# A change to a kernel

A Trainium2 kernel in raw Bass. Each change is traced through the code before it is run; then its result is given, and at the end why.

## The inputs

From the reference program:

~~~python
kernel_name = 'mk_adaln_d1_jaxref_r8_69dcf3'
~~~

The reference program's inputs, by name, type and shape:

~~~text
L0_attn_x: float32 [8, 512, 128]
L0_attn_Wq: float32 [128, 128]
L0_attn_Wk: float32 [128, 128]
L0_attn_Wv: float32 [128, 128]
L0_attn_Wo: float32 [128, 128]
L0_attn_Wg1: float32 [128, 8]
L0_attn_Wg2: float32 [8, 128]
L0_attn_ln_w: float32 [128]
L0_attn_ln_b: float32 [128]
L0_ffn_ln1_w: float32 [128]
L0_ffn_ln1_b: float32 [128]
L0_ffn_w_qkv: float32 [128, 384]
L0_ffn_w_proj: float32 [128, 128]
L0_ffn_ln2_w: float32 [128]
L0_ffn_ln2_b: float32 [128]
L0_ffn_gate_w: float32 [128, 8]
L0_ffn_gate_b: float32 [8]
L0_ffn_w1: float32 [8, 128, 512]
L0_ffn_w2: float32 [8, 512, 128]
L0_c: float32 [8, 128]
L0_wmod: float32 [128, 768]
~~~

## The kernel

This version passes the check below. Parts that the changes do not touch are left out, as marked.

~~~python
from contextlib import ExitStack
import numpy as np
import concourse.bass as bass
from concourse import mybir
F32 = mybir.dt.float32
F32R = mybir.dt.float32r
ALU = mybir.AluOpType
ACT = mybir.ActivationFunctionType
AX = mybir.AxisListType.X
P = 128
HEADS = 16
HD = P // HEADS
E = 8
LN_X, LN_ATTN, LN_X1, LN_H, LN_X2 = range(5)
LNS = 5
STEPS = 73
EPS = 1e-5
HG = 4
HJ = HEADS // HG
QR = 32
TABLE = {}
_at = 0
for _name, _n in (("ident", P), ("causal", P), ("blockdiag", P), ("head_mask", HEADS), ("cos", 4 * HD),
                  ("sin", 4 * HD), ("k_sel", 3), ("q_sel", 3), ("quad_mask", HJ), ("rank", E)):
    TABLE[_name] = (_at, _n)
    _at += _n
TABLE_COLS = _at
def constants(tokens):
    t = np.zeros((P, TABLE_COLS), np.float32)
    def put(name, values):
        a, n = TABLE[name]
        t[:, a:a + n] = np.asarray(values, np.float32).reshape(P, n)
# ... lines 33 to 45 left out
    put("q_sel", np.stack([np.choose(block, [1, -1, 1, 0]), np.choose(block, [0, 1, 0, 0]), 0 * p], -1))
    put("quad_mask", p[:, None] // QR == np.arange(HJ)[None, :])
    put("rank", np.broadcast_to(np.arange(E) - E, (P, E)))
    return t
def build(nc, a, out, scratch):
    B, S, D = a["x"].shape
    NT = S // P
    HID = a["w1"].shape[2]
    HT = HID // P
    NQ = HG * HJ * NT
    SCALE = float(1.0 / np.sqrt(HD))
    assert D == P and S == 512 and HT == 4 and NT == 4
    with ExitStack() as ctx:
        def sb(name, shape, dt=F32):
            return ctx.enter_context(nc.sbuf_tensor(name, shape, dt))
        def sem(name):
            return ctx.enter_context(nc.semaphore(name))
        table = sb("table", [P, TABLE_COLS])
        def const(name):
            s, n = TABLE[name]
            return table[:, s:s + n]
        ident = const("ident")
# ... lines 68 to 73 left out
        proj_w = sb("proj_w", [P, P])
        router_w = sb("router_w", [P, E])
        router_b = sb("router_b", [P, E])
        w1 = sb("w1", [P, E, HID])
        w2 = sb("w2", [P, E, HT, P])
        ln_cols = sb("ln_cols", [P, 6])
        minus_half = sb("minus_half", [P, NT])
        cT = sb("cT", [P, B])
        cth = sb("cth", [P, B])
        mod = sb("mod", [B, 6 * P])
# ... lines 84 to 90 left out
        norm = sb("norm", [P, NT, P])
        h = sb("h", [P, NT, P])
        hT = sb("hT", [P, S])
# ... lines 94 to 97 left out
        qT = sb("qT", [P, S])
        kT = sb("kT", [P, S])
        exps = sb("exps", [P, 3, HJ, 2, S])
        last_slot = exps[:, 2].rearrange("p b c d -> p (b c d)")
        scores_m = last_slot[:, 0:16 * P].rearrange("p (a h n) -> p a h n", a=2, h=8)
        tanh_qk, silu_qk = (last_slot[:, a:a + 2 * P * NT].rearrange("p (t n) -> p t n", t=NT)
                            for a in (16 * P, 16 * P + 2 * P * NT))
        acc = last_slot[:, 0:NT * P].rearrange("p (t n) -> p t n", t=NT)
        q_blocks = exps[:, :, :, :, :].rearrange("p a b c d -> p (a b c d)")[:, 0:NT * HEADS * P]\
            .rearrange("p (c h n) -> p c h n", c=NT, h=HEADS)
        state = sb("state", [P, 3, P])
        x1 = sb("x1", [P, NT, P])
        vones = sb("vones", [P, NT, HEADS, QR])
# ... lines 111 to 117 left out
        yT = sb("yT", [P, HG, S])
        recip = sb("recip", [P, NT, HEADS])
        logits = sb("logits", [P, NT, E])
        best = sb("best", [P, NT])
        onehot = sb("onehot", [P, NT, E])
        gelu = exps[:, 0:2].rearrange("p a b c d -> p a (b c d)")[:, :, 0:HT * S]\
            .rearrange("p a (t n) -> p a t n", t=HT)
        y_out = sb("y_out", [P, NT, P])
        bank = ctx.enter_context(nc.psum_tensor("bank", [P, 8, S], F32))
        loaded = sem("loaded")
        prepared = sem("prepared")
        silu_c = sem("silu_c")
        mod_mm = sem("mod_mm")
        mod_step = sem("mod_step")
        mod_ready = sem("mod_ready")
        mod_stored = sem("mod_stored")
        x_landed = sem("x_landed")
        mod_landed = sem("mod_landed")
        dve_step = sem("dve_step")
# ... lines 137 to 162 left out
        x1_ready = sem("x1_ready")
# ... lines 164 to 179 left out
        y_transposed = sem("y_transposed")
        y_ready = sem("y_ready")
        logits_mm = sem("logits_mm")
        up_mm = sem("up_mm")
        gelu_ready = sem("gelu_ready")
        down_mm = sem("down_mm")
        picked = sem("picked")
        y_final = sem("y_final")
        stored = sem("stored")
        N_FIRST, N_LOADS = 16, 17
        U = NQ // 2
        LAG_S2 = 16 + 8
        LAG_PV = 12
        block = ctx.enter_context(nc.Block())
        @block.sync
        def _(sp):
            def load(dst, src):
                sp.dma_start(dst, src).then_inc(loaded, 16)
            load(table[:, :], a["table"])
            load(cT[:, :], a["cT"])
            load(w1[:, 0:2, :].rearrange("p e n -> p (e n)")[:, 0:6 * P], a["wmod"])
            for n, name in enumerate(("Wq", "Wk", "Wv")):
                load(attn_w[:, n * P:(n + 1) * P], a[name])
            load(gate1_w[:, :], a["Wg1"])
            load(gate2_w[:, :], a["Wg2"])
            load(attn_wo[:, :], a["Wo"])
            load(msa_w[:, :], a["w_qkv"])
            load(proj_w[:, :], a["w_proj"])
            load(router_w[:, :], a["gate_w"])
            load(router_b[:, :], a["gate_b"].unsqueeze(0).broadcast_to([P, E]))
            load(ln_cols[:, :], a["ln_cols"])
            load(w1[:, 2:E, :], a["w1"][2:E].rearrange("e p n -> p e n"))
            load(w2[:, :, :, :], a["w2"].rearrange("e (t p) n -> p e t n", p=P))
            sp.wait_ge(mod_mm, 1)
            load(w1[:, 0:2, :], a["w1"][0:2].rearrange("e p n -> p e n"))
            sp.wait_ge(mod_ready, 1)
            sp.dma_start(scratch, mod[:, :]).then_inc(mod_stored, 16)
            sp.wait_ge(mod_stored, 16)
            with sp.Fori(0, B) as i:
                sp.wait_ge(x1_ready, i)
                sp.dma_start(x[:, :, :], a["x"][bass.ds(i, 1)].rearrange("a (t p) d -> p (a t) d", p=P))\
                    .then_inc(x_landed, 16)
                sp.wait_ge(y_final, i)
                sp.dma_start(mod_bc[:, :, :], scratch[bass.ds(i, 1)].rearrange("a (m d) -> a m d", d=P)
                             .broadcast_to([P, 6, P])).then_inc(mod_landed, 16)
                for g in range(HG):
                    sp.wait_ge(shiftT_ready, i * HG + g + 1)
                    for j in range(HJ):
                        r = QR * j + 3 * HD
                        sp.dma_start(q_quads[r:r + 2, g, j, :].bitcast(F32), shiftT[2 * j:2 * j + 2, g, :].bitcast(F32))\
                            .then_inc(shift_landed, 16)
                sp.wait_ge(y_final, i + 1)
                sp.dma_start(out[bass.ds(i, 1)].rearrange("a (t p) d -> p (a t) d", p=P), y_out[:, :, :])\
                    .then_inc(stored, 16)
            sp.wait_ge(stored, 16 * B)
        @block.gpsimd
        def _(pool):
            nc.gpsimd.memset(minus_half[:, :], -0.5).then_inc(prepared, 1)
            pool.wait_ge(loaded, 16 * N_LOADS)
            with pool.Fori(0, B) as i:
                def rsqrt(n):
                    pool.wait_ge(var_ready, i * LNS + n + 1)
                    nc.gpsimd.tensor_tensor(rstd[:, :], vareps[:, :], minus_half[:, :], ALU.pow)\
                        .then_inc(rstd_ready, 1)
                def modulate(n, scale, bias):
                    pool.wait_ge(norm_ready, i * LNS + (LN_X, LN_X1)[n] + 1)
                    nc.gpsimd.tensor_tensor(h[:, :, :], norm[:, :, :],
                                            mod_bc[:, scale, :].unsqueeze(1).broadcast_to([P, NT, P]), ALU.mult)\
                        .then_inc(pool_step, 1)
                    pool.wait_ge(pool_step, i * 2 + n + 1)
                    nc.gpsimd.tensor_tensor(h[:, :, :], h[:, :, :],
                                            mod_bc[:, bias, :].unsqueeze(1).broadcast_to([P, NT, P]), ALU.add)\
                        .then_inc(h_ready, 1)
                rsqrt(LN_X)
                modulate(0, 1, 0)
                pool.wait_ge(qT_ready, i + 1)
                for c in range(NT):
                    nc.gpsimd.tensor_tensor(q_blocks[:, c], qT[:, c * P:(c + 1) * P].unsqueeze(1)
                                            .broadcast_to([P, HEADS, P]),
                                            const("head_mask").unsqueeze(2).broadcast_to([P, HEADS, P]), ALU.mult)\
                        .then_inc(blocks_ready, 1)
                rsqrt(LN_ATTN)
                rsqrt(LN_X1)
                modulate(1, 4, 3)
                rsqrt(LN_H)
                for g in range(HG):
                    pool.wait_ge(parts_ready, i * 2 * HG + 2 * g + 2)
                    nc.gpsimd.tensor_tensor(q_quads[:, g], kq_parts[:, 2 * g + 1, :].bitcast(F32).unsqueeze(1)
                                            .broadcast_to([P, HJ, S]),
                                            const("quad_mask").unsqueeze(2).broadcast_to([P, HJ, S]), ALU.mult)\
                        .then_inc(quads_ready, 1)
                rsqrt(LN_X2)
        @block.scalar
        def _(act):
            act.wait_ge(loaded, 16 * N_FIRST)
            nc.scalar.activation(cth[:, :], cT[:, :], ACT.Tanh, scale=0.5).then_inc(silu_c, 1)
            with act.Fori(0, B) as i:
                def copy_T(n, w, b):
                    act.wait_ge(transposed, i * 5 + n + 1)
                    nc.scalar.activation(hT[:, :], bank[:, 7, :], ACT.Identity, scale=w, bias=b)\
                        .then_inc(hT_ready, 1)
                copy_T(0, 1.0, 0.0)
                act.wait_ge(qkv_mm, i + 1)
                nc.scalar.activation(tanh_qk[:, :, :], bank[:, 2:6, 0:2 * P], ACT.Tanh, scale=0.5)\
                    .then_inc(tanh_ready, 1)
                act.wait_ge(gate_mm, i + 1)
                nc.scalar.activation(tanh_gate[:, :, :].rearrange("p t n -> p (t n)"), bank[:, 7, :], ACT.Tanh,
                                     scale=0.5).then_inc(gate_ready, 1)
                act.wait_ge(qk_transposed, i + 1)
                nc.scalar.activation(qT[:, :], bank[:, 0, :], ACT.Identity).then_inc(qT_ready, 1)
                nc.scalar.activation(kT[:, :], bank[:, 1, :], ACT.Identity).then_inc(kT_ready, 1)
                copy_T(1, ln_cols[:, 0:1], ln_cols[:, 1:2])
                copy_T(2, ln_cols[:, 2:3], ln_cols[:, 3:4])
                for r in range(2 * HG):
                    act.wait_ge(qkproj_mm, i * 2 * HG + r + 1)
                    if r >= 2:
                        act.wait_ge(parts_ready, i * 2 * HG + r - 1)
                    s = const(("k_sel", "q_sel")[r % 2])
                    nc.scalar.activation(rounded[:, r % 2, :], bank[:, 2 + r % 4, :], ACT.Identity,
                                         scale=s[:, 0:1], bias=s[:, 2:3]).then_inc(rounded_ready, 1)
                def copy_y(g):
                    act.wait_ge(pv_mm, i * 2 * HG + 2 * g + 2)
                    nc.scalar.activation(yT[:, g, :], bank[:, 6, :], ACT.Identity).then_inc(yT_ready, 1)
                for u in range(U):
                    grp, j = u // HJ, u % HJ
                    act.wait_ge(s2_mm, i * U + u + 1)
                    if j == 0 and grp >= 3:
                        act.wait_ge(pv_mm, i * 2 * HG + grp - 2)
                    nc.scalar.activation(exps[:, grp % 3, j], bank[:, 2 + 2 * (u % 2):4 + 2 * (u % 2), :],
                                         ACT.Exp, scale=SCALE).then_inc(exp_ready, 1)
                    if u >= 12 and u % 8 == 4:
                        copy_y((u - 12) // 8)
                copy_y(HG - 1)
                copy_T(3, 1.0, 0.0)
                copy_T(4, ln_cols[:, 4:5], ln_cols[:, 5:6])
                for r in range(E * HT):
                    e, t = divmod(r, HT)
                    act.wait_ge(up_mm, i * E * HT + r + 1)
                    if t == 0 and e >= 2:
                        act.wait_ge(down_mm, i * E + e - 1)
                    nc.scalar.activation(gelu[:, e % 2, t, :], bank[:, 2 + r % 4, :], ACT.Gelu_apprx_tanh)\
                        .then_inc(gelu_ready, 1)
        @block.tensor
        def _(pe):
            mm = nc.tensor.matmul
            pe.wait_ge(silu_c, 2)
            wmod = w1[:, 0:2, :].rearrange("p e n -> p (e n)")
            mm(bank[0:B, 0, :], cth[:, :], wmod[:, 0:S], start=True, stop=True)
            mm(bank[0:B, 1, 0:2 * P], cth[:, :], wmod[:, S:6 * P], start=True, stop=True).then_inc(mod_mm, 1)
            pe.wait_ge(loaded, 16 * N_LOADS)
            pe.wait_ge(prepared, 12)
            with pe.Fori(0, B) as i:
                def tile(T, t):
                    return T[:, t * P:(t + 1) * P]
                def transpose_tiles(b, src, signal):
                    for t in range(NT):
                        last = nc.tensor.transpose(tile(bank[:, b, :], t), src(t), ident)
                    if signal is not None:
                        last.then_inc(signal, 1)
# ... lines 339 to 343 left out
                last.then_inc(qkv_mm, 1)
                mm(bank[0:HD, 6, :], gate1_w[:, :], hT[:, :], start=True, stop=True).then_inc(g1_mm, 1)
                pe.wait_ge(g1_ready, i + 1)
                for t in range(NT):
# ... lines 348 to 406 left out
                def k_part(g):
                    return kq_parts[:, 2 * g, :]
                def max_scores(a):
                    g, j, t = a // (HJ * NT), a // NT % HJ, a % NT
                    if j == t == 0:
                        pe.wait_ge(quads_ready, i * HG + g + 1)
                    if a >= 2:
                        pe.wait_ge(max_taken, i * NQ + a - 1)
                    mm(bank[:, a % 2, :], tile(q_quads[:, g, j], t), k_part(g), start=True, stop=True)\
                        .then_inc(max_mm, 1)
                def shift_rows(g):
                    pe.wait_ge(shift_ready, i * HG + g + 1)
                    if g >= 1:
                        pe.wait_ge(shiftT_ready, i * HG + g)
                    for t in range(NT):
                        last = mm(tile(bank[0:2 * HJ, 7, :], t), shift[:, g, t].rearrange("p j s -> p (j s)"),
                                  ident, start=True, stop=True)
                    last.then_inc(shift_mm, 1)
                def shifted_scores(m):
                    u, n = divmod(m, 2)
                    g, half, j = u // 8, u // 4 % 2, u % 4
                    if m % 16 == 0:
                        pe.wait_ge(shift_landed, i * 16 * HG * HJ + 16 * HJ * (g + 1))
                    if u >= 2 and n == 0:
                        pe.wait_ge(exp_ready, i * U + u - 1)
                    last = mm(bank[:, 2 + 2 * (u % 2) + n, :], tile(k_part(g), 2 * half + n), q_quads[:, g, j],
                              start=True, stop=True)
                    if n == 1:
                        last.then_inc(s2_mm, 1)
# ... lines 436 to 471 left out
                for t in range(NT):
                    last = mm(bank[:, 1, t * E:(t + 1) * E], tile(hT, t), router_w[:, :], start=True, stop=True)
                last.then_inc(logits_mm, 1)
                def up(e):
                    for t in range(HT):
                        r = e * HT + t
                        if r >= 4:
                            pe.wait_ge(gelu_ready, i * E * HT + r - 3)
                        mm(bank[:, 2 + r % 4, :], w1[:, e, t * P:(t + 1) * P], hT[:, :], start=True, stop=True)\
                            .then_inc(up_mm, 1)
                def down(e):
                    pe.wait_ge(gelu_ready, i * E * HT + (e + 1) * HT)
                    if e >= 2:
                        pe.wait_ge(picked, i * E + e - 1)
                    for t in range(NT):
                        for n in range(HT):
                            last = mm(tile(bank[:, 6 + e % 2, :], t), tile(gelu[:, e % 2, n], t), w2[:, e, n, :],
                                      start=n == 0, stop=n == HT - 1)
                    last.then_inc(down_mm, 1)
                up(0)
                for e in range(E):
                    if e + 1 < E:
                        up(e + 1)
                    down(e)
        @block.vector
        def _(dve):
            V = nc.vector
            dve.wait_ge(silu_c, 1)
            V.scalar_tensor_tensor(cth[:, :], cth[:, :], 1.0, cT[:, :], ALU.add, ALU.mult).then_inc(silu_c, 1)
            V.memset(rep_w[:, :, :, :, :, :].rearrange("p a b c d e -> p (a b c d e)"), 0.0).then_inc(prepared, 1)
            V.memset(vones[:, :, :, :].rearrange("p a b c -> p (a b c)"), 0.0).then_inc(prepared, 1)
            dve.wait_ge(prepared, 3)
            V.memset(vones[:, :, :, HD:HD + 1].rearrange("p a b c -> p (a b c)"), 1.0).then_inc(prepared, 1)
            for part in range(2):
                for g in range(HG):
                    src = msa_w[:, part * P + g * QR:part * P + (g + 1) * QR].rearrange("p (j d) -> p j d", d=HD)
                    V.tensor_copy(rep_w[:, part, g, :, 0:3, :], src.unsqueeze(2).broadcast_to([P, HJ, 3, HD]))\
                        .then_inc(prepared, 1)
            dve.wait_ge(mod_mm, 1)
            V.tensor_scalar(mod[:, 0:S], bank[0:B, 0, :], 0.5, None, ALU.mult).then_inc(mod_step, 1)
            V.tensor_scalar(mod[:, S:6 * P], bank[0:B, 1, 0:2 * P], 0.5, None, ALU.mult).then_inc(mod_step, 1)
            dve.wait_ge(mod_step, 2)
            for n, m in enumerate((1, 4)):
                V.tensor_scalar(mod[:, m * P:(m + 1) * P], mod[:, m * P:(m + 1) * P], 1.0, None, ALU.add)\
                    .then_inc(mod_step, 1)
            for n, m in enumerate((2, 5)):
                V.tensor_scalar(modt[:, m * P:(m + 1) * P], mod[:, m * P:(m + 1) * P], 0.0, 2.0, ALU.is_ge,
                                ALU.mult).then_inc(mod_step, 1)
            for n, m in enumerate((2, 5)):
                gate = mod[:, m * P:(m + 1) * P]
                dve.wait_ge(mod_step, 6 + 3 * n)
                V.scalar_tensor_tensor(gate, gate, -1.0, gate, ALU.mult, ALU.max).then_inc(mod_step, 1)
                dve.wait_ge(mod_step, 7 + 3 * n)
                V.tensor_scalar(gate, gate, 0.25, None, ALU.max).then_inc(mod_step, 1)
                dve.wait_ge(mod_step, 8 + 3 * n)
                V.scalar_tensor_tensor(gate, modt[:, m * P:(m + 1) * P], -1.0, gate, ALU.add, ALU.mult)\
                    .then_inc(mod_step, 1)
            dve.wait_ge(mod_step, 12)
            V.engine_nop().then_inc(mod_ready, 1)
            dve.wait_ge(prepared, 12)
            with dve.Fori(0, B) as i:
                steps = [0]
                def step(instruction):
                    steps[0] += 1
                    instruction.then_inc(dve_step, 1)
                def settle():
                    dve.wait_ge(dve_step, i * STEPS + steps[0])
                def layer_norm(n, src, eps):
                    for t in range(NT):
                        step(V.bn_stats(stats[:, t, :], src[:, t, :]))
                    settle()
                    (mean_e, var_e), (mean_o, var_o) = ((stats[:, :, n], stats[:, :, n + 1]) for n in (1, 4))
                    mean, diff, var = (moments[:, n, :] for n in range(3))
                    step(V.tensor_tensor(mean, mean_e, mean_o, ALU.add))
                    step(V.tensor_tensor(diff, mean_e, mean_o, ALU.subtract))
                    step(V.tensor_tensor(var, var_e, var_o, ALU.add))
                    settle()
                    step(V.tensor_scalar(mean, mean, 0.5, None, ALU.mult))
                    step(V.tensor_tensor(diff, diff, diff, ALU.mult))
                    step(V.tensor_scalar(var, var, 1.0 / P, eps, ALU.mult, ALU.add))
                    settle()
                    V.scalar_tensor_tensor(vareps[:, :], diff, 0.25, var, ALU.mult, ALU.add).then_inc(var_ready, 1)
                    dve.wait_ge(rstd_ready, i * LNS + n + 1)
                    for t in range(NT):
                        last = V.tensor_scalar(norm[:, t, :], src[:, t, :], mean[:, t:t + 1], rstd[:, t:t + 1],
                                               ALU.subtract, ALU.mult)
                    last.then_inc(norm_ready, 1)
# ... lines 559 to 580 left out
                def add_state(c):
                    dve.wait_ge(state_mm, i * (NT - 1) + c + 1)
                    masked = V.tensor_tensor(state[:, c, :], bank[:, 6, 0:P], const("blockdiag"), ALU.mult)
                    if c == 0:
                        masked.then_inc(state_ready, 1)
                    else:
                        step(masked)
                        settle()
                        V.tensor_tensor(state[:, c, :], state[:, c, :], state[:, c - 1, :], ALU.add)\
                            .then_inc(state_ready, 1)
                def gate_chunk(c):
                    dve.wait_ge(attn_mm, i * 2 * NT + 2 * c + 2)
                    V.scalar_tensor_tensor(h[:, c, :], tanh_gate[:, c, :], 1.0, bank[:, c % 2, 0:P],
                                           ALU.add, ALU.mult).then_inc(gated, 1)
# ... lines 595 to 609 left out
                layer_norm(LN_ATTN, h, 4 * EPS)
                def scaled(n, dst, src, m, plus):
                    step(V.tensor_tensor(dst[:, :, :], src, mod_bc[:, m, :].unsqueeze(1).broadcast_to([P, NT, P]),
                                         ALU.mult))
                    settle()
                    return V.tensor_tensor(dst[:, :, :], dst[:, :, :], plus[:, :, :], ALU.add)
                def tiles(b):
                    return bank[:, b, :].rearrange("p (t n) -> p t n", n=P)
                dve.wait_ge(out_mm, i * 2 + 1)
                scaled(0, x1, tiles(0), 2, x).then_inc(x1_ready, 1)
                dve.wait_ge(x1_ready, i + 1)
                layer_norm(LN_X1, x1, EPS)
                dve.wait_ge(h_ready, i * 2 + 2)
                layer_norm(LN_H, h, EPS)
# ... lines 624 to 632 left out
                def split_maxima(g):
                    dve.wait_ge(max_taken, i * NQ + 16 * (g + 1))
                    step(V.tensor_copy(negmax_hi[:, g], negmax[:, g]))
                    settle()
                    hi = negmax_hi[:, g].bitcast(F32).rearrange("p j t -> p t j")
                    step(V.tensor_copy(shift[:, g, :, :, 0], hi))
                    V.tensor_tensor(shift[:, g, :, :, 1], negmax[:, g].rearrange("p j t -> p t j"), hi,
                                    ALU.subtract).then_inc(shift_ready, 1)
                def copy_shift(g):
                    dve.wait_ge(shift_mm, i * HG + g + 1)
                    V.tensor_copy(shiftT[:, g, :], bank[0:2 * HJ, 7, :]).then_inc(shiftT_ready, 1)
                for a in range(NQ):
                    g, j, t = a // (HJ * NT), a // NT % HJ, a % NT
# ... lines 646 to 660 left out
                dve.wait_ge(out_mm, i * 2 + 2)
                V.tensor_tensor(h[:, :, :], tiles(0), h[:, :, :], ALU.add).then_inc(x2_ready, 1)
                dve.wait_ge(x2_ready, i + 1)
                layer_norm(LN_X2, h, EPS)
# ... lines 665 to 675 left out
                settle()
                step(V.tensor_reduce(best[:, :], onehot[:, :, :], AX, ALU.min))
                settle()
                step(V.tensor_tensor(onehot[:, :, :], rank_bc, best_bc, ALU.is_equal))
                settle()
                for e in range(E):
                    dve.wait_ge(down_mm, i * E + e + 1)
                    for t in range(NT):
                        last = V.scalar_tensor_tensor(acc[:, t, :], tiles(6 + e % 2)[:, t, :], onehot[:, t, e:e + 1],
                                                      (h if e == 0 else acc)[:, t, :], ALU.mult, ALU.add)
                    last.then_inc(picked, 1)
                    dve.wait_ge(picked, i * E + e + 1)
                dve.wait_ge(stored, 16 * i)
                scaled(1, y_out, acc[:, :, :], 5, x1).then_inc(y_final, 1)
                assert steps[0] == STEPS, steps
def kernel(**inputs):
    import concourse.bacc as bacc
    from concourse.bass_utils import run_bass_kernel_spmd
    g = {k: np.ascontiguousarray(v) for k, v in inputs.items()}
    x = g["L0_attn_x"]
    arrays = {"x": x, "table": constants(x.shape[1]), "cT": np.ascontiguousarray(g["L0_c"].T), "wmod": g["L0_wmod"],
              "ln_cols": np.ascontiguousarray(np.stack([g[k] for k in (
                  "L0_attn_ln_w", "L0_attn_ln_b", "L0_ffn_ln1_w", "L0_ffn_ln1_b", "L0_ffn_ln2_w",
                  "L0_ffn_ln2_b")], axis=1))}
    for k in ("Wq", "Wk", "Wv", "Wo", "Wg1", "Wg2"):
        arrays[k] = g["L0_attn_" + k]
    for k in ("w_qkv", "w_proj", "gate_w", "gate_b", "w1", "w2"):
        arrays[k] = g["L0_ffn_" + k]
    nc = bacc.Bacc("TRN2", target_bir_lowering=False, num_devices=1)
    aps = {k: nc.dram_tensor("in_" + k, v.shape, F32, kind="ExternalInput").ap() for k, v in arrays.items()}
    out = nc.dram_tensor("out_0", x.shape, F32, kind="ExternalOutput").ap()
    scratch = nc.dram_tensor("modulation", (x.shape[0], 6 * P), F32).ap()
    build(nc, aps, out, scratch)
    r = run_bass_kernel_spmd(nc, [{"in_" + k: v for k, v in arrays.items()}], core_ids=[0])
    return r.results[0]["out_0"]
~~~

## The check

Each version is built for the chip and then run in the instruction-level simulator with its race detector on. The run must end, and the outputs must be finite and agree with the reference within bounds. A version can fail by a data race, a semaphore race, a deadlock, NaN or inf, wrong values, a read of memory that it has not written, or a refusal by the build. The simulator fills memory that was never written with NaN and refuses most reads of bytes that still belong to an earlier tile.

## Change 1, to the kernel above

~~~diff
--- before.py
+++ after.py
@@ -4,6 +4,7 @@
 from concourse import mybir
 F32 = mybir.dt.float32
 F32R = mybir.dt.float32r
+U32 = mybir.dt.uint32
 ALU = mybir.AluOpType
 ACT = mybir.ActivationFunctionType
 AX = mybir.AxisListType.X
@@ -13,15 +14,19 @@
 E = 8
 LN_X, LN_ATTN, LN_X1, LN_H, LN_X2 = range(5)
 LNS = 5
-STEPS = 73
+STEPS = 74
 EPS = 1e-5
 HG = 4
 HJ = HEADS // HG
 QR = 32
+TILES = 32
+SLOT_TILES = TILES + E
+RING = 4
 TABLE = {}
 _at = 0
 for _name, _n in (("ident", P), ("causal", P), ("blockdiag", P), ("head_mask", HEADS), ("cos", 4 * HD),
-                  ("sin", 4 * HD), ("k_sel", 3), ("q_sel", 3), ("quad_mask", HJ), ("rank", E)):
+                  ("sin", 4 * HD), ("k_sel", 3), ("q_sel", 3), ("quad_mask", HJ), ("rank", E), ("ones", P),
+                  ("tile_starts", TILES), ("slot_tiles", SLOT_TILES), ("before", E * E), ("upto", E * E)):
     TABLE[_name] = (_at, _n)
     _at += _n
 TABLE_COLS = _at
@@ -46,15 +51,21 @@
     put("q_sel", np.stack([np.choose(block, [1, -1, 1, 0]), np.choose(block, [0, 1, 0, 0]), 0 * p], -1))
     put("quad_mask", p[:, None] // QR == np.arange(HJ)[None, :])
     put("rank", np.broadcast_to(np.arange(E) - E, (P, E)))
+    put("ones", np.ones((P, P)))
+    put("tile_starts", np.broadcast_to(P * np.arange(TILES), (P, TILES)))
+    put("slot_tiles", np.broadcast_to(np.arange(SLOT_TILES), (P, SLOT_TILES)))
+    e = np.arange(E)
+    put("before", np.broadcast_to((e[None, :] < e[:, None]).reshape(-1), (P, E * E)))
+    put("upto", np.broadcast_to((e[None, :] <= e[:, None]).reshape(-1), (P, E * E)))
     return t
-def build(nc, a, out, scratch):
+def build(nc, a, out, scratch, residual, z_slots, y_slots):
     B, S, D = a["x"].shape
     NT = S // P
     HID = a["w1"].shape[2]
     HT = HID // P
     NQ = HG * HJ * NT
     SCALE = float(1.0 / np.sqrt(HD))
-    assert D == P and S == 512 and HT == 4 and NT == 4
+    assert D == P and S == 512 and HT == 4 and NT == 4 and B * NT == TILES and SLOT_TILES % RING == 0
     with ExitStack() as ctx:
         def sb(name, shape, dt=F32):
             return ctx.enter_context(nc.sbuf_tensor(name, shape, dt))
@@ -74,8 +85,6 @@
         proj_w = sb("proj_w", [P, P])
         router_w = sb("router_w", [P, E])
         router_b = sb("router_b", [P, E])
-        w1 = sb("w1", [P, E, HID])
-        w2 = sb("w2", [P, E, HT, P])
         ln_cols = sb("ln_cols", [P, 6])
         minus_half = sb("minus_half", [P, NT])
         cT = sb("cT", [P, B])
@@ -98,11 +107,15 @@
         qT = sb("qT", [P, S])
         kT = sb("kT", [P, S])
         exps = sb("exps", [P, 3, HJ, 2, S])
+        wide = exps[:, :, :, :, :].rearrange("p a b c d -> p (a b c d)")
+        wmod = wide[:, 0:6 * P]
+        w1 = wide[:, 0:E * HID].rearrange("p (e n) -> p e n", e=E)
+        w2 = wide[:, E * HID:2 * E * HID].rearrange("p (e t n) -> p e t n", e=E, t=HT)
+        residual_in = wide[:, 2 * E * HID:2 * E * HID + TILES * P].rearrange("p (t n) -> p t n", n=P)
         last_slot = exps[:, 2].rearrange("p b c d -> p (b c d)")
         scores_m = last_slot[:, 0:16 * P].rearrange("p (a h n) -> p a h n", a=2, h=8)
         tanh_qk, silu_qk = (last_slot[:, a:a + 2 * P * NT].rearrange("p (t n) -> p t n", t=NT)
                             for a in (16 * P, 16 * P + 2 * P * NT))
-        acc = last_slot[:, 0:NT * P].rearrange("p (t n) -> p t n", t=NT)
         q_blocks = exps[:, :, :, :, :].rearrange("p a b c d -> p (a b c d)")[:, 0:NT * HEADS * P]\
             .rearrange("p (c h n) -> p c h n", c=NT, h=HEADS)
         state = sb("state", [P, 3, P])
@@ -120,9 +133,31 @@
         logits = sb("logits", [P, NT, E])
         best = sb("best", [P, NT])
         onehot = sb("onehot", [P, NT, E])
-        gelu = exps[:, 0:2].rearrange("p a b c d -> p a (b c d)")[:, :, 0:HT * S]\
-            .rearrange("p a (t n) -> p a t n", t=HT)
         y_out = sb("y_out", [P, NT, P])
+        onehots = sb("onehots", [P, TILES, E])
+        z_all = sb("z_all", [P, TILES, P])
+        y_all = z_all
+        totals = sb("totals", [P, 2, TILES, E])
+        counts = sb("counts", [P, E])
+        over = sb("over", [P, E, TILES])
+        tiles_of = sb("tiles_of", [P, E])
+        square = sb("square", [P, E, E])
+        starts = sb("starts", [P, E])
+        ends = sb("ends", [P, E])
+        place = sb("place", [P, TILES, E])
+        slot_f = sb("slot_f", [P, TILES])
+        slot = sb("slot", [P, TILES], U32)
+        past = sb("past", [P, SLOT_TILES, E])
+        expert_f = sb("expert_f", [P, SLOT_TILES])
+        expert = sb("expert", [P, SLOT_TILES], U32)
+        zeros = sb("zeros", [P, P])
+        z_in = sb("z_in", [P, RING, P])
+        zT = sb("zT", [P, 2, P])
+        gelu = yT[:, 0:2]
+        geluT = yT[:, 2:4]
+        y_tile = sb("y_tile", [P, RING, P])
+        gate_b_rows = vones[:, :, :, :].rearrange("p a b c -> p (a b c)")[:, 0:B * P]\
+            .rearrange("p (b n) -> p b n", b=B)
         bank = ctx.enter_context(nc.psum_tensor("bank", [P, 8, S], F32))
         loaded = sem("loaded")
         prepared = sem("prepared")
@@ -130,7 +165,6 @@
         mod_mm = sem("mod_mm")
         mod_step = sem("mod_step")
         mod_ready = sem("mod_ready")
-        mod_stored = sem("mod_stored")
         x_landed = sem("x_landed")
         mod_landed = sem("mod_landed")
         dve_step = sem("dve_step")
@@ -180,13 +214,31 @@
         y_transposed = sem("y_transposed")
         y_ready = sem("y_ready")
         logits_mm = sem("logits_mm")
+        kept = sem("kept")
+        stored = sem("stored")
+        zeroed = sem("zeroed")
+        counted = sem("counted")
+        route_step = sem("route_step")
+        slots_ready = sem("slots_ready")
+        experts_ready = sem("experts_ready")
+        scattered = sem("scattered")
+        w_loaded = sem("w_loaded")
+        residual_landed = sem("residual_landed")
+        z_landed = sem("z_landed")
+        z_mm = sem("z_mm")
+        zT_done = sem("zT_done")
         up_mm = sem("up_mm")
-        gelu_ready = sem("gelu_ready")
+        gelu_done = sem("gelu_done")
+        gelu_mm = sem("gelu_mm")
+        geluT_done = sem("geluT_done")
         down_mm = sem("down_mm")
-        picked = sem("picked")
-        y_final = sem("y_final")
-        stored = sem("stored")
-        N_FIRST, N_LOADS = 16, 17
+        y_done = sem("y_done")
+        y_stored = sem("y_stored")
+        gathered = sem("gathered")
+        final_step = sem("final_step")
+        row_done = sem("row_done")
+        out_stored = sem("out_stored")
+        N_LOADS = 14
         U = NQ // 2
         LAG_S2 = 16 + 8
         LAG_PV = 12
@@ -197,7 +249,7 @@
                 sp.dma_start(dst, src).then_inc(loaded, 16)
             load(table[:, :], a["table"])
             load(cT[:, :], a["cT"])
-            load(w1[:, 0:2, :].rearrange("p e n -> p (e n)")[:, 0:6 * P], a["wmod"])
+            load(wmod, a["wmod"])
             for n, name in enumerate(("Wq", "Wk", "Wv")):
                 load(attn_w[:, n * P:(n + 1) * P], a[name])
             load(gate1_w[:, :], a["Wg1"])
@@ -208,18 +260,14 @@
             load(router_w[:, :], a["gate_w"])
             load(router_b[:, :], a["gate_b"].unsqueeze(0).broadcast_to([P, E]))
             load(ln_cols[:, :], a["ln_cols"])
-            load(w1[:, 2:E, :], a["w1"][2:E].rearrange("e p n -> p e n"))
-            load(w2[:, :, :, :], a["w2"].rearrange("e (t p) n -> p e t n", p=P))
-            sp.wait_ge(mod_mm, 1)
-            load(w1[:, 0:2, :], a["w1"][0:2].rearrange("e p n -> p e n"))
             sp.wait_ge(mod_ready, 1)
-            sp.dma_start(scratch, mod[:, :]).then_inc(mod_stored, 16)
-            sp.wait_ge(mod_stored, 16)
+            sp.dma_start(scratch, mod[:, :]).then_inc(stored, 16)
+            sp.wait_ge(stored, 16)
             with sp.Fori(0, B) as i:
-                sp.wait_ge(x1_ready, i)
+                sp.wait_ge(x1_ready, i + 1)
                 sp.dma_start(x[:, :, :], a["x"][bass.ds(i, 1)].rearrange("a (t p) d -> p (a t) d", p=P))\
                     .then_inc(x_landed, 16)
-                sp.wait_ge(y_final, i)
+                sp.wait_ge(kept, i + 1)
                 sp.dma_start(mod_bc[:, :, :], scratch[bass.ds(i, 1)].rearrange("a (m d) -> a m d", d=P)
                              .broadcast_to([P, 6, P])).then_inc(mod_landed, 16)
                 for g in range(HG):
@@ -228,13 +276,40 @@
                         r = QR * j + 3 * HD
                         sp.dma_start(q_quads[r:r + 2, g, j, :].bitcast(F32), shiftT[2 * j:2 * j + 2, g, :].bitcast(F32))\
                             .then_inc(shift_landed, 16)
-                sp.wait_ge(y_final, i + 1)
-                sp.dma_start(out[bass.ds(i, 1)].rearrange("a (t p) d -> p (a t) d", p=P), y_out[:, :, :])\
+                sp.wait_ge(kept, i + 2)
+                sp.dma_start(residual[bass.ds(i, 1)].rearrange("a (t p) d -> p (a t) d", p=P), y_out[:, :, :])\
                     .then_inc(stored, 16)
-            sp.wait_ge(stored, 16 * B)
+            sp.wait_ge(kept, B + 1)
+            sp.dma_start(w1, a["w1"].rearrange("e p n -> p e n")).then_inc(w_loaded, 16)
+            sp.dma_start(w2, a["w2"].rearrange("e (t p) n -> p e t n", p=P)).then_inc(w_loaded, 16)
+            sp.wait_ge(stored, 16 * (B + 1))
+            sp.dma_start(residual_in, residual.rearrange("b (t p) d -> p (b t) d", p=P)).then_inc(residual_landed, 16)
+            sp.dma_start(gate_b_rows, scratch[:, 5 * P:6 * P].unsqueeze(0).broadcast_to([P, B, P]))\
+                .then_inc(residual_landed, 16)
+            sp.wait_ge(scattered, 16 * TILES)
+            def load_z(n, ring):
+                sp.dma_start(z_in[:, ring, :], z_slots[bass.ds(n * P, P), :]).then_inc(z_landed, 16)
+            def store_y(n, ring):
+                sp.wait_ge(y_done, n + 1)
+                sp.dma_start(y_slots[bass.ds(n * P, P), :], y_tile[:, ring, :]).then_inc(y_stored, 16)
+            for n in range(RING):
+                load_z(n, n)
+            with sp.Fori(1, SLOT_TILES // RING) as k:
+                for r in range(RING):
+                    sp.wait_ge(z_mm, (k - 1) * RING + r + 1)
+                    load_z(k * RING + r, r)
+                    store_y((k - 1) * RING + r, r)
+            for n in range(SLOT_TILES - RING, SLOT_TILES):
+                store_y(n, n % RING)
+            for b in range(B):
+                sp.wait_ge(row_done, b + 1)
+                sp.dma_start(out[b].rearrange("(t p) d -> p t d", p=P), y_all[:, b * NT:(b + 1) * NT, :])\
+                    .then_inc(out_stored, 16)
+            sp.wait_ge(out_stored, 16 * B)
         @block.gpsimd
         def _(pool):
             nc.gpsimd.memset(minus_half[:, :], -0.5).then_inc(prepared, 1)
+            nc.gpsimd.memset(zeros[:, :], 0.0).then_inc(zeroed, 1)
             pool.wait_ge(loaded, 16 * N_LOADS)
             with pool.Fori(0, B) as i:
                 def rsqrt(n):
@@ -269,9 +344,22 @@
                                             const("quad_mask").unsqueeze(2).broadcast_to([P, HJ, S]), ALU.mult)\
                         .then_inc(quads_ready, 1)
                 rsqrt(LN_X2)
+            pool.wait_ge(slots_ready, 1)
+            pool.wait_ge(zeroed, 17)
+            for t in range(TILES):
+                pool.indirect_dma_start(z_slots, bass.IndirectOffsetOnAxis(ap=slot[:, t:t + 1], axis=0),
+                                        z_all[:, t, :], None).then_inc(scattered, 16)
+            pool.wait_ge(y_stored, 16 * SLOT_TILES)
+            for t in range(TILES):
+                pool.indirect_dma_start(y_all[:, t, :], None, y_slots,
+                                        bass.IndirectOffsetOnAxis(ap=slot[:, t:t + 1], axis=0))\
+                    .then_inc(gathered, 16)
         @block.scalar
         def _(act):
-            act.wait_ge(loaded, 16 * N_FIRST)
+            act.wait_ge(zeroed, 1)
+            act.dma_start(z_slots.rearrange("(t p) d -> p t d", p=P),
+                          zeros[:, :].unsqueeze(1).broadcast_to([P, SLOT_TILES, P])).then_inc(zeroed, 16)
+            act.wait_ge(loaded, 16 * N_LOADS)
             nc.scalar.activation(cth[:, :], cT[:, :], ACT.Tanh, scale=0.5).then_inc(silu_c, 1)
             with act.Fori(0, B) as i:
                 def copy_T(n, w, b):
@@ -312,18 +400,30 @@
                 copy_y(HG - 1)
                 copy_T(3, 1.0, 0.0)
                 copy_T(4, ln_cols[:, 4:5], ln_cols[:, 5:6])
-                for r in range(E * HT):
-                    e, t = divmod(r, HT)
-                    act.wait_ge(up_mm, i * E * HT + r + 1)
-                    if t == 0 and e >= 2:
-                        act.wait_ge(down_mm, i * E + e - 1)
-                    nc.scalar.activation(gelu[:, e % 2, t, :], bank[:, 2 + r % 4, :], ACT.Gelu_apprx_tanh)\
-                        .then_inc(gelu_ready, 1)
+            def copy_z(n, r):
+                act.wait_ge(z_mm, n + 1)
+                nc.scalar.activation(zT[:, r % 2, :], bank[:, r % 2, 0:P], ACT.Identity, scale=ln_cols[:, 4:5],
+                                     bias=ln_cols[:, 5:6]).then_inc(zT_done, 1)
+            def activate(n, r):
+                act.wait_ge(up_mm, n + 1)
+                nc.scalar.activation(gelu[:, r % 2], bank[:, 2 + r % 2, :], ACT.Gelu_apprx_tanh)\
+                    .then_inc(gelu_done, 1)
+            copy_z(0, 0)
+            for n in range(RING):
+                copy_z(n + 1, n + 1)
+                activate(n, n)
+            with act.Fori(1, SLOT_TILES // RING - 1) as k:
+                for r in range(RING):
+                    copy_z(k * RING + r + 1, r + 1)
+                    activate(k * RING + r, r)
+            for n in range(SLOT_TILES - RING, SLOT_TILES):
+                if n + 1 < SLOT_TILES:
+                    copy_z(n + 1, n + 1)
+                activate(n, n)
         @block.tensor
         def _(pe):
             mm = nc.tensor.matmul
             pe.wait_ge(silu_c, 2)
-            wmod = w1[:, 0:2, :].rearrange("p e n -> p (e n)")
             mm(bank[0:B, 0, :], cth[:, :], wmod[:, 0:S], start=True, stop=True)
             mm(bank[0:B, 1, 0:2 * P], cth[:, :], wmod[:, S:6 * P], start=True, stop=True).then_inc(mod_mm, 1)
             pe.wait_ge(loaded, 16 * N_LOADS)
@@ -472,27 +572,61 @@
                 for t in range(NT):
                     last = mm(bank[:, 1, t * E:(t + 1) * E], tile(hT, t), router_w[:, :], start=True, stop=True)
                 last.then_inc(logits_mm, 1)
-                def up(e):
-                    for t in range(HT):
-                        r = e * HT + t
-                        if r >= 4:
-                            pe.wait_ge(gelu_ready, i * E * HT + r - 3)
-                        mm(bank[:, 2 + r % 4, :], w1[:, e, t * P:(t + 1) * P], hT[:, :], start=True, stop=True)\
-                            .then_inc(up_mm, 1)
-                def down(e):
-                    pe.wait_ge(gelu_ready, i * E * HT + (e + 1) * HT)
-                    if e >= 2:
-                        pe.wait_ge(picked, i * E + e - 1)
-                    for t in range(NT):
-                        for n in range(HT):
-                            last = mm(tile(bank[:, 6 + e % 2, :], t), tile(gelu[:, e % 2, n], t), w2[:, e, n, :],
-                                      start=n == 0, stop=n == HT - 1)
-                    last.then_inc(down_mm, 1)
-                up(0)
-                for e in range(E):
-                    if e + 1 < E:
-                        up(e + 1)
-                    down(e)
+            pe.wait_ge(kept, B + 1)
+            flat = onehots[:, :, :].rearrange("p t e -> p (t e)")
+            mm(bank[:, 0, 0:TILES * E], const("causal"), flat, start=True, stop=True)
+            mm(bank[:, 1, 0:TILES * E], const("ones"), flat, start=True, stop=True).then_inc(counted, 1)
+            def transpose_z(n, r):
+                pe.wait_ge(z_landed, 16 * (n + 1))
+                nc.tensor.transpose(bank[:, r % 2, 0:P], z_in[:, r % RING, :], ident).then_inc(z_mm, 1)
+            def expert_of(n):
+                return pe.value_load(expert[0:1, bass.ds(n, 1)], min_val=0, max_val=E - 1)
+            def up(n, r, first):
+                pe.wait_ge(zT_done, n + 1)
+                if not first:
+                    pe.wait_ge(gelu_done, n - 1)
+                mm(bank[:, 2 + r % 2, :], zT[:, r % 2, :], w1[:, bass.ds(expert_of(n), 1), :]
+                   .rearrange("p a n -> p (a n)"), start=True, stop=True).then_inc(up_mm, 1)
+            def transpose_gelu(n, r):
+                pe.wait_ge(gelu_done, n + 1)
+                for t in range(HT):
+                    last = nc.tensor.transpose(bank[:, 4 + r % 2, t * P:(t + 1) * P],
+                                               gelu[:, r % 2, t * P:(t + 1) * P], ident)
+                last.then_inc(gelu_mm, 1)
+            def down(n, r, first):
+                pe.wait_ge(geluT_done, n + 1)
+                if not first:
+                    pe.wait_ge(y_done, n - 1)
+                e = expert_of(n)
+                for t in range(HT):
+                    last = mm(bank[:, 6 + r % 2, 0:P], geluT[:, r % 2, t * P:(t + 1) * P],
+                              w2[:, bass.ds(e, 1), t, :].rearrange("p a n -> p (a n)"),
+                              start=t == 0, stop=t == HT - 1)
+                last.then_inc(down_mm, 1)
+            pe.wait_ge(experts_ready, 1)
+            pe.wait_ge(w_loaded, 32)
+            transpose_z(0, 0)
+            for n in range(RING):
+                transpose_z(n + 1, n + 1)
+                up(n, n, n < 2)
+                if n >= 1:
+                    transpose_gelu(n - 1, n - 1)
+                if n >= 2:
+                    down(n - 2, n - 2, n < 4)
+            with pe.Fori(1, SLOT_TILES // RING - 1) as k:
+                for r in range(RING):
+                    transpose_z(k * RING + r + 1, r + 1)
+                    up(k * RING + r, r, False)
+                    transpose_gelu(k * RING + r - 1, r - 1)
+                    down(k * RING + r - 2, r - 2, False)
+            for n in range(SLOT_TILES - RING, SLOT_TILES + 2):
+                if n + 1 < SLOT_TILES:
+                    transpose_z(n + 1, n + 1)
+                if n < SLOT_TILES:
+                    up(n, n, False)
+                if n - 1 < SLOT_TILES:
+                    transpose_gelu(n - 1, n - 1)
+                down(n - 2, n - 2, False)
         @block.vector
         def _(dve):
             V = nc.vector
@@ -527,7 +661,9 @@
                 V.scalar_tensor_tensor(gate, modt[:, m * P:(m + 1) * P], -1.0, gate, ALU.add, ALU.mult)\
                     .then_inc(mod_step, 1)
             dve.wait_ge(mod_step, 12)
-            V.engine_nop().then_inc(mod_ready, 1)
+            V.memset(y_out[:, 0, 0:1], 0.0).then_inc(x1_ready, 1)
+            V.memset(y_out[:, 0, 1:2], 0.0).then_inc(kept, 1)
+            V.memset(y_out[:, 0, 2:3], 0.0).then_inc(mod_ready, 1)
             dve.wait_ge(prepared, 12)
             with dve.Fori(0, B) as i:
                 steps = [0]
@@ -617,7 +753,7 @@
                     return bank[:, b, :].rearrange("p (t n) -> p t n", n=P)
                 dve.wait_ge(out_mm, i * 2 + 1)
                 scaled(0, x1, tiles(0), 2, x).then_inc(x1_ready, 1)
-                dve.wait_ge(x1_ready, i + 1)
+                dve.wait_ge(x1_ready, i + 2)
                 layer_norm(LN_X1, x1, EPS)
                 dve.wait_ge(h_ready, i * 2 + 2)
                 layer_norm(LN_H, h, EPS)
@@ -676,18 +812,78 @@
                 settle()
                 step(V.tensor_reduce(best[:, :], onehot[:, :, :], AX, ALU.min))
                 settle()
-                step(V.tensor_tensor(onehot[:, :, :], rank_bc, best_bc, ALU.is_equal))
+                step(V.tensor_tensor(onehots[:, bass.ds(i * NT, NT), :], rank_bc, best_bc, ALU.is_equal))
+                step(V.tensor_copy(z_all[:, bass.ds(i * NT, NT), :], norm[:, :, :]))
+                dve.wait_ge(stored, 16 * i + 16)
+                scaled(1, y_out, h[:, :, :], 5, x1).then_inc(kept, 1)
                 settle()
-                for e in range(E):
-                    dve.wait_ge(down_mm, i * E + e + 1)
-                    for t in range(NT):
-                        last = V.scalar_tensor_tensor(acc[:, t, :], tiles(6 + e % 2)[:, t, :], onehot[:, t, e:e + 1],
-                                                      (h if e == 0 else acc)[:, t, :], ALU.mult, ALU.add)
-                    last.then_inc(picked, 1)
-                    dve.wait_ge(picked, i * E + e + 1)
-                dve.wait_ge(stored, 16 * i)
-                scaled(1, y_out, acc[:, :, :], 5, x1).then_inc(y_final, 1)
+                dve.wait_ge(kept, i + 2)
                 assert steps[0] == STEPS, steps
+            count = [0]
+            def route(instruction):
+                count[0] += 1
+                instruction.then_inc(route_step, 1)
+                dve.wait_ge(route_step, count[0])
+            def by_tile(b):
+                return bank[:, b, 0:TILES * E].rearrange("p (t e) -> p t e", e=E)
+            dve.wait_ge(counted, 1)
+            route(V.tensor_copy(totals[:, 0], by_tile(1)))
+            src, ahead = 0, 1
+            while ahead < TILES:
+                V.tensor_copy(totals[:, 1 - src, 0:ahead], totals[:, src, 0:ahead])\
+                    .then_inc(route_step, 1)
+                count[0] += 1
+                route(V.tensor_tensor(totals[:, 1 - src, ahead:TILES], totals[:, src, ahead:TILES],
+                                      totals[:, src, 0:TILES - ahead], ALU.add))
+                src, ahead = 1 - src, 2 * ahead
+            inclusive = totals[:, src]
+            route(V.tensor_tensor(over[:, :, :], inclusive[:, TILES - 1, :].unsqueeze(2).broadcast_to([P, E, TILES]),
+                                  const("tile_starts").unsqueeze(1).broadcast_to([P, E, TILES]), ALU.is_gt))
+            route(V.tensor_reduce(tiles_of[:, :], over[:, :, :], AX, ALU.add))
+            for name, sums in (("before", starts), ("upto", ends)):
+                route(V.tensor_tensor(square[:, :, :], tiles_of[:, :].unsqueeze(1).broadcast_to([P, E, E]),
+                                      const(name).rearrange("p (a b) -> p a b", b=E), ALU.mult))
+                route(V.tensor_reduce(sums[:, :], square[:, :, :], AX, ALU.add))
+            route(V.tensor_tensor(past[:, :, :], const("slot_tiles").unsqueeze(2).broadcast_to([P, SLOT_TILES, E]),
+                                  ends[:, :].unsqueeze(1).broadcast_to([P, SLOT_TILES, E]), ALU.is_ge))
+            route(V.tensor_reduce(expert_f[:, :], past[:, :, :], AX, ALU.add))
+            V.tensor_scalar(expert[:, :], expert_f[:, :], float(E - 1), None, ALU.min).then_inc(experts_ready, 1)
+            route(V.tensor_scalar(starts[:, :], starts[:, :], float(P), -1.0, ALU.mult, ALU.add))
+            route(V.tensor_tensor(place[:, :, :], by_tile(0), inclusive, ALU.add))
+            route(V.tensor_tensor(place[:, :, :], place[:, :, :], by_tile(1), ALU.subtract))
+            route(V.tensor_tensor(place[:, :, :], place[:, :, :],
+                                  starts[:, :].unsqueeze(1).broadcast_to([P, TILES, E]), ALU.add))
+            route(V.tensor_tensor(place[:, :, :], place[:, :, :], onehots[:, :, :], ALU.mult))
+            route(V.tensor_reduce(slot_f[:, :], place[:, :, :], AX, ALU.add))
+            V.tensor_scalar(slot[:, :], slot_f[:, :], 0.0, float(SLOT_TILES * P - 1), ALU.max, ALU.min)\
+                .then_inc(slots_ready, 1)
+            def copy_geluT(n, r):
+                dve.wait_ge(gelu_mm, n + 1)
+                V.tensor_copy(geluT[:, r % 2], bank[:, 4 + r % 2, :]).then_inc(geluT_done, 1)
+            def copy_y(n, r, first):
+                dve.wait_ge(down_mm, n + 1)
+                if not first:
+                    dve.wait_ge(y_stored, 16 * (n + 1 - RING))
+                V.tensor_copy(y_tile[:, r % RING, :], bank[:, 6 + r % 2, 0:P]).then_inc(y_done, 1)
+            for n in range(2 * RING):
+                copy_geluT(n, n)
+                if n >= 1:
+                    copy_y(n - 1, n - 1, n <= RING)
+            with dve.Fori(2, SLOT_TILES // RING) as k:
+                for r in range(RING):
+                    copy_geluT(k * RING + r, r)
+                    copy_y(k * RING + r - 1, r - 1, False)
+            copy_y(SLOT_TILES - 1, SLOT_TILES - 1, False)
+            dve.wait_ge(residual_landed, 32)
+            for b in range(B):
+                rows = slice(b * NT, (b + 1) * NT)
+                dve.wait_ge(gathered, 16 * NT * (b + 1))
+                V.tensor_tensor(y_all[:, rows, :], y_all[:, rows, :],
+                                gate_b_rows[:, b, :].unsqueeze(1).broadcast_to([P, NT, P]), ALU.mult)\
+                    .then_inc(final_step, 1)
+                dve.wait_ge(final_step, b + 1)
+                V.tensor_tensor(y_all[:, rows, :], y_all[:, rows, :], residual_in[:, rows, :], ALU.add)\
+                    .then_inc(row_done, 1)
 def kernel(**inputs):
     import concourse.bacc as bacc
     from concourse.bass_utils import run_bass_kernel_spmd
@@ -705,6 +901,8 @@
     aps = {k: nc.dram_tensor("in_" + k, v.shape, F32, kind="ExternalInput").ap() for k, v in arrays.items()}
     out = nc.dram_tensor("out_0", x.shape, F32, kind="ExternalOutput").ap()
     scratch = nc.dram_tensor("modulation", (x.shape[0], 6 * P), F32).ap()
-    build(nc, aps, out, scratch)
+    residual = nc.dram_tensor("residual", x.shape, F32).ap()
+    z_slots, y_slots = (nc.dram_tensor(n, (SLOT_TILES * P, P), F32).ap() for n in ("z_slots", "y_slots"))
+    build(nc, aps, out, scratch, residual, z_slots, y_slots)
     r = run_bass_kernel_spmd(nc, [{"in_" + k: v for k, v in arrays.items()}], core_ids=[0])
     return r.results[0]["out_0"]
~~~

### Trace

1. Hunks in order.
 - Constants: `U32`, `STEPS` 74, `TILES` 32, `SLOT_TILES` 40, `RING` 4, and five new table entries.
 - Buffers: `w1`, `w2`, `wmod` and `residual_in` become views of `exps`. `gelu` and `geluT` become views of `yT`, `gate_b_rows` a view of `vones`, and `y_all` is `z_all`. Routing buffers are new.
 - Semaphores: `z_landed`, `y_stored`, `gathered`, `scattered` and others are added. `picked`, `y_final` and `gelu_ready` go.
 - Sync: 14 loads, residual stored per row, then a slot-tile load/store loop.
 - GpSimd: 32 scatters and 32 gathers. Scalar: zero fill of `z_slots`, then `copy_z`/`activate`.
 - Tensor: counting matmuls on banks 0 and 1, then a pipeline on banks 0 to 7.
 - Vector: priming memsets, routing, PSUM evacuation, final sum.

2. Do the views fit? `exps` holds 3·4·2·512 = 12288 columns. `w1` takes 0–4095, `w2` 4096–8191, `residual_in` 8192–12287. `gate_b_rows` needs 8·128 = 1024 of 2048 columns of `vones`. About 29.5 KiB per partition is added and 32 KiB is removed, so space is no problem.

3. Who still uses `exps` when the weights arrive? Sync passes `sp.wait_ge(kept, B + 1)` first. The last `kept` comes after the last row's x2 and LN, hence after its PV matmuls. `wmod` sits in columns 0–767, and DVE waits `mod_mm` before the loop in which anything overwrites them. Both are ordered.

4. Do the primed counts work? `x1_ready`, `kept` and `mod_ready` get one from memsets issued after `mod_step` 12. At i=0 Sync waits `x1_ready` 1 and `kept` 1. The residual store waits `kept` 2, which row 0 gives. DVE waits `stored` 16 (the scratch store), then 32 at i=1 (residual store 0). The last wait of 16·9 matches nine stores. `STEPS`: one step is added, the `z_all` copy, giving 74. There are 14 loads, matching `N_LOADS`.

5. With the expert section gone, can Tensor start row i+1 too early and overwrite bank 1 before the logits are read? Row i+1's transposes consume h or norm tiles derived from DVE's next `norm_ready`, which DVE issues after finishing row i. The exact waits at the loop head are left out (lines 339–343), so this rests on that data dependence.

6. Are the routing numbers right? The scan doubles 1, 2, 4, 8, 16, and each stage waits on `route_step`, the copy's increment counted too. `over` counts starts 128k below the total, which is the ceiling of total/128. At most 32 + 7 = 39 tiles are needed against 40. `expert` counts ends at or below the tile number, capped at 7. The slot is within-tile rank + inclusive − the tile's own total + 128·start − 1. The direction of `causal` is in left-out lines. Each DVE instruction has at most one PSUM tensor input.

7. `experts_ready` is raised before `place` reads banks 0 and 1. Could `transpose_z(0)` overwrite them? It also waits on `z_landed`. Those loads follow `scattered` 512, and the scatters follow `slots_ready`, which comes after the last `place` work. The overwrite cannot happen.

8. Pipeline buffers, at Tensor trip n.
 - `transpose_z(n+1)` writes bank (n+1)%2. `up(n-1)` had already waited `zT_done` n, so `copy_z(n-1)` is done.
 - `up(n)` waits `gelu_done` n−1 for bank 2+n%2.
 - `transpose_gelu(n-1)` follows `down(n-3)`, which waited `geluT_done` n−2.
 - `down` waits `y_done` n−1.
 - `zT`, `gelu` and `geluT` are rewritten only after matmuls that follow their readers, and matmuls complete in program order.
 - Negative r gives banks 5, 7 and 6, with the right parity.

9. Trip ends and deadlock. Tensor's loop k=1..8 transposes up to tile 36, and its tail does 37 to 39, `transpose_gelu(39)` at n=40 and `down(39)` at n=41. DVE ends with `copy_y(39)`. Sync's `store_y(n)` needs `down(n)` at trip n+2, which needs tile n+3 loaded; load n+4 is issued before that store. No cycle appears.

10. Memory never written? `z_slots` is zeroed by a DMA, and scatters wait `zeroed` 17 (1 from the memset, 16 from the DMA). All 40 `y_slots` tiles are stored, and the gathers wait for 640. `residual_in` follows `stored` 144. Every read has a writer.

11. Now the counting of DMA completions. Sync issues four loads with no wait between them: `for n in range(RING): load_z(n, n)`, each `.then_inc(z_landed, 16)` on one semaphore. Tensor uses the first after `pe.wait_ge(z_landed, 16 * (n + 1))`, which is 16. Does 16 mean load 0 has landed? Each DMA's 16 is posted piecewise by the engines it runs on. Both sides here have 128 as the outer dimension, so k=16 and sixteen engines finish independently. With loads 0 to 3 in flight, 10 increments from load 0 and 6 from load 1 make 16. The Trainium skill's DMA page says that two in-flight DMAs sharing one semaphore can satisfy such a wait before the earlier one has landed, measured as stale partitions, and asks for one semaphore per in-flight slot. Queue order is no rescue: the same page says completion is not FIFO per issuing engine.

12. Does anything else order it? `load_z(1)` follows `load_z(0)` with no wait on `z_landed` on Sync. In the steady loop, load n+4 waits `z_mm` n+1 and, for n ≥ 1, comes behind `store_y(n-1)`, which needs tile n+2 loaded; load n+3 may still be in flight. At k=5, r=0, load 20 joins load 19, and the wait for 16·20 guards load 19. The pattern recurs on every trip.

13. The same form appears twice more. `y_stored`: `copy_y(4)` waits 16 while stores 0 to 3 may all be in flight, so `y_tile[0]` could be overwritten early. `gathered`: GpSimd issues 32 gathers back to back, and DVE waits 64 for row 0, a count that gathers 4 to 31 can help to reach. By contrast `scattered`, `w_loaded` and `residual_landed` wait for the full total, which only complete sets can reach. `shift_landed` in the kept code waits partial totals too; the call order between its groups lies in left-out lines.

14. Weighing. Routing, views, banks and counts hold. The fault is a partial-count wait on a semaphore shared by DMAs in flight. The first met is `z_landed` at 16, present on every schedule because four loads are issued unguarded. It is chiefly a wait that different increments can meet; the data race on `z_in` follows from it. The forecast is a semaphore race. The remaining chance of passing is that the check takes DMAs of one queue as completing in order, which the printed lines do not settle.

Verdict before the run: it fails with a semaphore race (chance of passing: 32 in 100).

### Result

The version failed with a semaphore race.

~~~text
SemaphoreRace: PE (I-1626) waits for semaphore $165 z_landed >= 16, which can be met by SP (I-131) (incremented it to 16) and also by SP (I-134) (incremented it to 64): on hardware the wait may pass after either.
~~~

## Trying a fix

Step 11 found it: PE's wait for `z_landed` at 16 is met by SP's I-131, or by I-134, which brought 64. Each ring slot needs its own semaphore. Step 13's `y_stored` needs the same; `gathered` can wait for its full total of 512.

~~~diff
--- before.py
+++ after.py
@@ -225,5 +225,5 @@
         w_loaded = sem("w_loaded")
         residual_landed = sem("residual_landed")
-        z_landed = sem("z_landed")
+        z_landed = [sem(f"z_landed{r}") for r in range(RING)]
         z_mm = sem("z_mm")
         zT_done = sem("zT_done")
@@ -234,5 +234,5 @@
         down_mm = sem("down_mm")
         y_done = sem("y_done")
-        y_stored = sem("y_stored")
+        y_stored = [sem(f"y_stored{r}") for r in range(RING)]
         gathered = sem("gathered")
         final_step = sem("final_step")
@@ -289,8 +289,8 @@
             sp.wait_ge(scattered, 16 * TILES)
             def load_z(n, ring):
-                sp.dma_start(z_in[:, ring, :], z_slots[bass.ds(n * P, P), :]).then_inc(z_landed, 16)
+                sp.dma_start(z_in[:, ring, :], z_slots[bass.ds(n * P, P), :]).then_inc(z_landed[ring], 16)
             def store_y(n, ring):
                 sp.wait_ge(y_done, n + 1)
-                sp.dma_start(y_slots[bass.ds(n * P, P), :], y_tile[:, ring, :]).then_inc(y_stored, 16)
+                sp.dma_start(y_slots[bass.ds(n * P, P), :], y_tile[:, ring, :]).then_inc(y_stored[ring], 16)
             for n in range(RING):
                 load_z(n, n)
@@ -350,5 +350,6 @@
                 pool.indirect_dma_start(z_slots, bass.IndirectOffsetOnAxis(ap=slot[:, t:t + 1], axis=0),
                                         z_all[:, t, :], None).then_inc(scattered, 16)
-            pool.wait_ge(y_stored, 16 * SLOT_TILES)
+            for r in range(RING):
+                pool.wait_ge(y_stored[r], 16 * (SLOT_TILES // RING))
             for t in range(TILES):
                 pool.indirect_dma_start(y_all[:, t, :], None, y_slots,
@@ -578,5 +579,5 @@
             mm(bank[:, 1, 0:TILES * E], const("ones"), flat, start=True, stop=True).then_inc(counted, 1)
             def transpose_z(n, r):
-                pe.wait_ge(z_landed, 16 * (n + 1))
+                pe.wait_ge(z_landed[r % RING], (n - r % RING + RING) * (16 // RING))
                 nc.tensor.transpose(bank[:, r % 2, 0:P], z_in[:, r % RING, :], ident).then_inc(z_mm, 1)
             def expert_of(n):
@@ -864,5 +865,5 @@
                 dve.wait_ge(down_mm, n + 1)
                 if not first:
-                    dve.wait_ge(y_stored, 16 * (n + 1 - RING))
+                    dve.wait_ge(y_stored[r % RING], (n - r % RING) * (16 // RING))
                 V.tensor_copy(y_tile[:, r % RING, :], bank[:, 6 + r % 2, 0:P]).then_inc(y_done, 1)
             for n in range(2 * RING):
@@ -878,5 +879,5 @@
             for b in range(B):
                 rows = slice(b * NT, (b + 1) * NT)
-                dve.wait_ge(gathered, 16 * NT * (b + 1))
+                dve.wait_ge(gathered, 16 * TILES)
                 V.tensor_tensor(y_all[:, rows, :], y_all[:, rows, :],
                                 gate_b_rows[:, b, :].unsqueeze(1).broadcast_to([P, NT, P]), ALU.mult)\
~~~

On each slot's semaphore the next DMA follows the wait for the previous one: load n+4 follows `z_mm` n+1, and store n+4 follows `copy_y(n + 4)`. Ten DMAs per slot end at 160, so the four Pool waits want full totals. For r = -1 the slot is 3 and the store count 16(k-1), as needed. Six semaphores are added. The remaining risk is a later race or wrong routed values that the first stop hid. Chance of passing: 82 in 100.

The patched version passed the check.

The run confirms that the checker accepts all three changed counts and finds no further fault; the patched version was not run on a chip. It cures the fault in the ring, with one DMA in flight per slot semaphore. For `gathered` it asks for more than row 0 needs: the overlap of later gathers with earlier rows' final sums and stores is given up. One semaphore per row would keep it. No run tested a hunk alone.

## Why change 1 failed

The message names the fault, and the Trainium skill's DMA page gives the reason: a DMA's 16 arrives in parts. So while the DMAs that it counts are in flight, a wait for part of a total is safe only if every uncounted increment comes after the wait, or after the counted ones. Before the change these lines did not exist; per-row DMAs such as the `x_landed` load, held by `x1_ready`, went one at a time.

A chip could read stale data: that page reports stale partitions from this pattern in one test program on trn2. This kernel on a chip is not run.

The trace in hindsight. The forecast before the first run was right. Steps 11 and 12 decided it, and step 11's counts hold; step 13 found the two sister cases, both changed in the patched version. In step 8, `y_done` n−1 is the count for `down(n)`; the `down(n - 2)` that trip n runs waits for n−3, and the bank is still guarded. Step 2's 29.5 KiB is a little low: the new buffers and table columns come to about 30 KiB, still under the 32 KiB removed. The result settles step 14's doubt for this wait: for `z_landed` at 16 the checker does not take these loads of one queue as completing in order. Steps 5 and 6 rested on left-out lines (the loop head, the direction of `causal`), as did the `shift_landed` remark in step 13; the patched version passed with all of these untouched.

To carry over. When several DMAs share a semaphore, check whether a wait for part of the total can be filled by a DMA that it does not count, one ordered neither after the wait nor after the counted DMAs. One semaphore per slot, with the slot's next DMA issued after the wait for its last one, passes this test; so does a wait for the full total.
